# A change to a kernel

A Trainium2 kernel in raw Bass. Each change is traced through the code before it is run; then its result is given, and at the end why.

## The inputs

The reference program's inputs, by name, type and shape:

~~~text
L0_attn_hidden_states: float32 [4, 512, 256]
L0_attn_norm1_w: float32 [256]
L0_attn_in_proj_w: float32 [256, 1288]
L0_attn_conv_w: float32 [768, 4]
L0_attn_conv_b: float32 [768]
L0_attn_dt_bias: float32 [8]
L0_attn_A_log: float32 [8]
L0_attn_D_param: float32 [8]
L0_attn_mixer_norm_w: float32 [512]
L0_attn_out_proj_w: float32 [512, 256]
L0_attn_norm2_w: float32 [256]
L0_attn_gate_w: float32 [256, 704]
L0_attn_up_w: float32 [256, 704]
L0_attn_down_w: float32 [704, 256]
L0_ffn_gate_w: float32 [256, 8]
L0_ffn_w1: float32 [8, 256, 896]
L0_ffn_w2: float32 [8, 896, 256]
L0_ffn_w3: float32 [8, 256, 896]
~~~

## The kernel

This version passes the check below. Parts that the changes do not touch are left out, as marked.

~~~python
from contextlib import ExitStack
import numpy as np
import concourse.bass as bass
from concourse import mybir
P = 128
SEQS, SEQ = 4, 512
TOKENS = SEQS * SEQ
CH = SEQ // P
D = 256
KD = D // P
INNER = 512
HEADS, HD = 8, 64
# ... lines 13 to 18 left out
JB = -(-INTER // P)
REST = INTER - (JB - 1) * P
assert 2 * REST == P
E, TOP = 8, 2
# ... lines 23 to 29 stand in the diff
EXPERT = 2 * KD * M + MB * D
EARLY = 2
assert EARLY % 2 == 0 and E % 2 == 0 and TILES % 2 == 1
LN_EPS, RMS_EPS = 1e-5, 1e-6
# ... lines 34 to 39 left out
AX = mybir.AxisListType.X
C_ID, C_UPTO, C_AFTER, C_BEFORE, C_ONES = 0, P, 2 * P, 3 * P, 4 * P
C_RANK = 5 * P
C_FULL = C_RANK + E
C_TILE = C_FULL + LIST + 1
C_ROW = C_TILE + TILES
# ... lines 46 to 52 stand in the diff
V_DTB = V_CB + CB
V_ALOG = V_DTB + HEADS
V_D = V_ALOG + HEADS
N_VEC = V_D + HEADS
def constants():
    c = np.zeros((P, N_CONST), np.float32)
    r = np.arange(P)
    c[:, C_ID:C_ID + P] = np.eye(P)
    c[:, C_UPTO:C_UPTO + P] = r[:, None] <= r[None, :]
    c[:, C_AFTER:C_AFTER + P] = r[:, None] > r[None, :]
    c[:, C_BEFORE:C_BEFORE + P] = r[:, None] < r[None, :]
# ... lines 64 to 70 stand in the diff
    c[:, C_POW:C_POW + 4] = -0.5
    return c
class Steps:
    def __init__(self, eng, sem, length):
        self.eng, self.sem, self.length = eng, sem, length
    def start(self, n):
        self.n, self.k = n, 0
    def then(self, ins):
        self.k += 1
        assert self.k <= self.length
        ins.then_inc(self.sem, 1)
        self.eng.wait_ge(self.sem, self.n * self.length + self.k)
    def end(self):
        assert self.k == self.length, (self.k, self.length)
def nth(n, per, k):
    return n * per + (k + 1)
def build(nc, hidden, vecs, consts, in_proj, out_proj, gate_w, up_w, down_w,
# ... lines 88 to 91 left out
    with ctx:
        def sem(name):
            return ctx.enter_context(nc.semaphore(name))
        COLS = 53200
        big = ctx.enter_context(nc.sbuf_tensor("big", [P, COLS], F32))
        at = [0]
        def cols(*shape):
            n = int(np.prod(shape))
            a = at[0]
            at[0] += n
            assert at[0] <= COLS, at[0]
            v = big[:, a:a + n]
            if len(shape) == 2:
                v = v.rearrange("p (a b) -> p a b", b=shape[1])
            if len(shape) == 3:
                v = v.rearrange("p (a b c) -> p a b c", b=shape[1], c=shape[2])
            return v
# ... lines 109 to 159 left out
        hot_token = tuple(cols(CH * TOP, E * LIST) for _ in range(SEQS))
        hot_weight = tuple(cols(CH * TOP, E * LIST) for _ in range(SEQS))
        hot_slot = tuple(cols(CH * TOP, P) for _ in range(SEQS))
        lists = cols(2 * P)
        upto_q = cols(CH * TOP, LIST + 1)
        is_q = cols(CH * TOP, LIST)
# ... lines 166 to 172 stand in the diff
        xg = cols(2, KD * P)
        xT = cols(KD, P)
        sa = cols(2, HALF)
# ... lines 176 to 178 left out
        full = cols(E, LIST)
        at[0] = max(at[0], late_end)
        cst = cols(N_CONST)
# ... lines 182 to 187 left out
        rmx, rmx2, rm1, rm2, rd, re_, rden = (cols(CH) for _ in range(7))
        slotf = tuple(cols(CH, TOP) for _ in range(SEQS))
        token = cols(CH, TOP)
# ... lines 191 to 202 stand in the diff
        wts = cols(TILES)
        gidx = cols(2).bitcast(I32)
        sidx = cols(1).bitcast(I32)
        ident = cst[:, C_ID:C_ID + P]
        tri_upto = cst[:, C_UPTO:C_UPTO + P]
        tri_after = cst[:, C_AFTER:C_AFTER + P]
        tri_before = cst[:, C_BEFORE:C_BEFORE + P]
        ones = cst[:, C_ONES:C_ONES + P]
# ... lines 211 to 216 left out
        TURN0, TURN1, DIAG, STATES, MISC = 3, 4, 5, 6, 7
# ... lines 218 to 221 left out
        def z_bank(n, t):
            return (PROJ_AT[n] + CB + t) % STREAM if n > 0 else (DIAG, STATES)[t % 2]
# ... lines 224 to 229 left out
        small_in, win_in, wout_in, wout_scaled, rest_in, x_first, x_rest = map(sem, ("small_in", "win_in", "wout_in", "wout_scaled", "rest_in", "x_first", "x_rest"))
        early_in, expert_in, zeroed, pads_out = map(sem, ("early_in", "expert_in", "zeroed", "pads_out"))
        aneg_exp, aneg_ready, run_zero, pad_zero = map(sem, ("aneg_exp", "aneg_ready", "run_zero", "pad_zero"))
        ln1_var, ln1_r, h_ready, hT_ps, hT0_taken, hT1_taken = map(sem, ("ln1_var", "ln1_r", "h_ready", "hT_ps", "hT0_taken", "hT1_taken"))
        dt_ps, dt_taken, dt_abs, dt_exp, dA_ready, dec_ps, dec_taken = map(sem, ("dt_ps", "dt_taken", "dt_abs", "dt_exp", "dA_ready", "dec_ps", "dec_taken"))
        xbc_ps, tap_done, conv_taken, xc_ready = map(sem, ("xbc_ps", "tap_done", "conv_taken", "xc_ready"))
        z_ps, z_taken = map(sem, ("z_ps", "z_taken"))
        xs_ps, xs_taken, bg_ps, bt_taken, gm_ready = map(sem, ("xs_ps", "xs_taken", "bg_ps", "bt_taken", "gm_ready"))
        cumT_taken, cums_taken, cum_out, apart_ready, decays = map(sem, ("cumT_taken", "cums_taken", "cum_out", "apart_ready", "decays"))
        cum_in = tuple(map(sem, ("cum0_in", "cum1_in", "cum2_in", "cum3_in")))
        xdt_ready, xdtd_ready, xsd_ready, em_ready = map(sem, ("xdt_ready", "xdtd_ready", "xsd_ready", "em_ready"))
        off_ps, off_scaled, y_ps, y_taken, s_ps, s_taken, y2_ready, y3_ready, y4_ready, ssy_ready, ry_ready = map(sem, ("off_ps", "off_scaled", "y_ps", "y_taken", "s_ps", "s_taken", "y2_ready", "y3_ready", "y4_ready", "ssy_ready", "ry_ready"))
        yT_ps, yT_taken, o_ps, o_taken, xh_ready, ssh_ready, rh_ready = map(sem, ("yT_ps", "yT_taken", "o_ps", "o_taken", "xh_ready", "ssh_ready", "rh_ready"))
        h2_ready, h2T_ps, h2T0_taken, h2T1_taken = map(sem, ("h2_ready", "h2T_ps", "h2T0_taken", "h2T1_taken"))
        gate_ps, gate_taken, up_ps, up_taken, down_ps, down_taken = map(sem, ("gate_ps", "gate_taken", "up_ps", "up_taken", "down_ps", "down_taken"))
        ln2_var, ln2_r, xn_ready, xn_out, x1_out = map(sem, ("ln2_var", "ln2_r", "xn_ready", "xn_out", "x1_out"))
        xnT_ps, xnT_taken, lg_ps, lg_taken = map(sem, ("xnT_ps", "xnT_taken", "lg_ps", "lg_taken"))
        route_d, route_e, sel_ready, pos_ps, pos_taken = map(sem, ("route_d", "route_e", "sel_ready", "pos_ps", "pos_taken"))
        weighed, place_ready, hot_ready, hot_placed, lists_ps, lists_taken, chosen_ready, erow_ready, recT_ps, ids_ready = map(sem, ("weighed", "place_ready", "hot_ready", "hot_placed", "lists_ps", "lists_taken", "chosen_ready", "erow_ready", "recT_ps", "ids_ready"))
        hot_step, weigh_step, top_step = map(sem, ("hot_step", "weigh_step", "top_step"))
# ... lines 250 to 256 stand in the diff
        block = ctx.enter_context(nc.Block())
        @block.sync
        def _(sp):
            xv = hidden.rearrange("(t p) d -> p t d", p=P)
            sp.dma_start(x[:, 0:CH, :], xv[:, 0:CH, :]).then_inc(x_first, 16)
            sp.dma_start(cst, consts).then_inc(small_in, 16)
            sp.dma_start(vec, vecs).then_inc(small_in, 16)
            sp.dma_start(win, in_proj.rearrange("(k p) n -> p k n", p=P)).then_inc(win_in, 16)
            sp.dma_start(wout, out_proj.rearrange("(k p) n -> p k n", p=P)).then_inc(wout_in, 16)
            sp.dma_start(x[:, CH:, :], xv[:, CH:, :]).then_inc(x_rest, 16)
            for w, full_part, half_part in ((gate_w, wgate, 0), (up_w, wup, REST)):
                w = w.rearrange("(k p) n -> p k n", p=P)
                sp.dma_start(full_part, w[:, :, 0:INTER - REST]).then_inc(rest_in, 16)
                sp.dma_start(wlast[:, :, half_part:half_part + REST], w[:, :, INTER - REST:INTER]).then_inc(rest_in, 16)
            sp.dma_start(wdown[:, 0:JB - 1, :], down_w[0:(JB - 1) * P, :].rearrange("(k p) n -> p k n", p=P)).then_inc(rest_in, 16)
            sp.dma_start(wdown[P - REST:P, JB - 1, :], down_w[(JB - 1) * P:INTER, :]).then_inc(rest_in, 16)
            sp.dma_start(wr, router_w.rearrange("(k p) n -> p k n", p=P)).then_inc(rest_in, 16)
            sp.wait_ge(zeroed, 1)
            sp.dma_start(xn_rows[TOKENS:, :], zero).then_inc(pads_out, 16)
            sp.dma_start(out[TOKENS:, :], zero).then_inc(pads_out, 16)
            def load_expert(e, done):
                a = e * EXPERT
                for w, off in ((w1, 0), (w3, KD * M)):
                    sp.dma_start(big[:, a + off:a + off + KD * M].rearrange("p (k n) -> p k n", k=KD),
                                 w[e].rearrange("(k p) n -> p k n", p=P)).then_inc(done, 16)
                sp.dma_start(big[:, a + 2 * KD * M:a + EXPERT].rearrange("p (k n) -> p k n", k=MB),
                             w2[e].rearrange("(k p) n -> p k n", p=P)).then_inc(done, 16)
            def load_next(e):
                if e > EARLY:
                    sp.wait_ge(expert_in, 48 * (e - EARLY))
                load_expert(e, expert_in)
            def spread(n):
                rows = cum_rows[n * CH * HEADS:(n + 1) * CH * HEADS, :]
                sp.wait_ge(cumT_taken, n + 1)
                sp.dma_start(rows, cumT[0:CH * HEADS, :]).then_inc(cum_out, 16)
                sp.wait_ge(cum_out, 16 * (n + 1))
                if n >= 2:
                    sp.wait_ge(y_ps, nth(n - 2, CH, CH - 1))
                for c in range(CH):
                    sp.dma_start(em[n % 2][:, c, :].unsqueeze(1),
                                 rows[c * HEADS:(c + 1) * HEADS, :].rearrange("(o h) l -> o (h l)", o=1).unsqueeze(0).to_broadcast([P, 1, HEADS * P])).then_inc(cum_in[c], 16)
            x1_rows = out[0:TOKENS, :].rearrange("(t p) d -> p t d", p=P)
            xn_tiles = xn_rows[0:TOKENS, :].rearrange("(t p) d -> p t d", p=P)
            def store_x1(n):
                q = slice(n * CH, (n + 1) * CH)
                sp.wait_ge(down_taken, nth(n, CH, CH - 1))
                sp.dma_start(x1_rows[:, q, :], x[:, q, :]).then_inc(x1_out, 16)
            def store_xn(n):
                sp.wait_ge(xn_ready, n + 1 if n < SEQS - 1 else SEQS + 1)
                sp.dma_start(xn_tiles[:, n * CH:(n + 1) * CH, :], xn).then_inc(xn_out, 16)
# ... lines 307 to 314 left out
            sp.wait_ge(y4_ready, nth(2, CH, CH - 1))
            sp.wait_ge(pads_out, 32)
# ... lines 317 to 320 left out
            sp.wait_ge(o_taken, SEQS * CH)
            sp.wait_ge(ssy_ready, SEQS * CH)
            load_next(EARLY)
            store_x1(3)
            store_xn(3)
            sp.wait_ge(x1_out, 16 * SEQS)
            sp.wait_ge(xn_out, 16 * SEQS)
# ... lines 328 to 333 stand in the diff
        def _(pe):
            mm = nc.tensor.matmul
            def transposed(out_ap, in_ap, n=P):
# ... lines 337 to 479 left out
            def out_(n, c):
# ... lines 481 to 487 left out
                elif c == 2 and n >= 2:
                    pe.wait_ge(lg_taken, n - 1)
# ... lines 490 to 505 left out
            def xnT_(n, part):
                pe.wait_ge(xn_ready, n + 1)
                if n < SEQS - 2:
                    pe.wait_ge(yT_taken, nth(n + 2, CH, part))
# ... lines 510 to 517 left out
            def logits(n, part):
                pe.wait_ge(xnT_taken, nth(n, CH // 2, part))
                if n == 2 or n == 1 and part == 0:
                    pe.wait_ge(pos_taken, n)
                else:
                    pe.wait_ge(o_taken, nth(n + 2, CH, part))
                for t in range(2):
                    to = M_LG + (part * 2 + t) * E
                    for k in range(KD):
                        last = mm(bank(MISC)[:, to:to + E], xnT[:, t * KD + k, :], wr[:, k, :], start=(k == 0), stop=(k == KD - 1))
                if part == 1:
                    last.then_inc(lg_ps, 1)
            def positions(n, ts=ALL):
                pe.wait_ge(sel_ready, n + 1)
                if n < 2:
                    pe.wait_ge(o_taken, nth(3, CH, 3 * n))
                elif n == 2:
                    pe.wait_ge(lg_taken, 3)
                else:
                    pe.wait_ge(pos_taken, n)
                s = sel[:, ts, :].rearrange("p a b -> p (a b)")
                m = (ts.stop - ts.start) * E
                to = M_CUM + ts.start * E
                mm(bank(MISC)[:, to:to + m], tri_before, s, start=True, stop=True)
                mm(bank(MISC)[:, to + CH * E:to + CH * E + m], ones, s, start=True, stop=True).then_inc(pos_ps, 1)
            def turn_half(part):
                n, ts = HALVES[part]
                pe.wait_ge(xn_ready, n + 1)
                pe.wait_ge(xnT_taken, (SEQS - 1) * (CH // 2) + part)
# ... lines 547 to 550 left out
            def half_logits(part):
                n, ts = HALVES[part]
                pe.wait_ge(xnT_taken, (SEQS - 1) * (CH // 2) + 1 + part)
                if part == 1:
                    pe.wait_ge(lg_taken, SEQS)
                for t in range(ts.start, ts.stop):
                    for k in range(KD):
                        last = mm(bank(DIAG)[:, t * E:(t + 1) * E], h2T[:, k, t * P:(t + 1) * P], wr[:, k, :],
# ... lines 559 to 567 stand in the diff
                for k in range(TOP):
                    for i, hot in enumerate((hot_token, hot_weight)):
                        last = mm(bank(STATES)[:, i * P:(i + 1) * P], hot[n][:, t * TOP + k, :], hot_slot[n][:, t * TOP + k, :],
                                  start=False, stop=(n == SEQS - 1 and t == CH - 1 and k == TOP - 1 and i == 1))
                if n == SEQS - 1 and t == CH - 1:
                    last.then_inc(lists_ps, 1)
# ... lines 574 to 580 stand in the diff
            def mlp_gate(n, j):
                if j == 0:
                    pe.wait_ge(h2T0_taken, n + 1)
                    pe.wait_ge(h2T1_taken, n + 1)
# ... lines 585 to 624 left out
            def keep_warm(bk, times):
                for _ in range(times):
                    mm(bank(bk)[:, 0:D], ident, cst[:, 0:D], start=True, stop=True)
# ... lines 628 to 788 left out
            positions(1)
            keep_warm(DIAG, WARM_LAST)
# ... lines 791 to 802 left out
            positions(2)
# ... lines 804 to 808 left out
            place_(0, 0)
            place_(0, 1)
            place_(0, 2)
# ... lines 812 to 836 stand in the diff
                    last = transposed(bank(6)[:, k * P:(k + 1) * P], xg[:, half, k * P:(k + 1) * P])
                last.then_inc(xT_ps, 1)
            def expert_of(i):
# ... lines 840 to 846 left out
            def down(i, half, e, first=False):
                if isinstance(i, int) and i == TILES - 1:
# ... lines 849 to 886 left out
            pe.wait_ge(b_taken, TILES)
# ... lines 888 to 892 left out
        def _(act):
            A = nc.scalar.activation
            act.wait_ge(small_in, 32)
            A(aneg, vec[:, V_ALOG:V_ALOG + HEADS], ACT.Exp).then_inc(aneg_exp, 1)
            def hT0(n):
                act.wait_ge(hT_ps, nth(n, 2, 0))
                A(hT[:, 0, :], bank(TURN0), ACT.Copy, scale=vec[:, V_N1:V_N1 + 1]).then_inc(hT0_taken, 1)
            def dt_e(n):
                act.wait_ge(dt_abs, n + 1)
                A(dtu, dta, ACT.Exp, scale=-1.0).then_inc(dt_exp, 1)
            def dec_e(n):
# ... lines 904 to 907 left out
                A(cumT[0:CH * HEADS, :], bank(MISC)[0:CH * HEADS, M_CUM:M_CUM + P], ACT.Copy).then_inc(cumT_taken, 1)
                A(cums.rearrange("p a b -> p (a b)"), bank(MISC)[:, M_DT + CH * HEADS:M_DT + 2 * CH * HEADS], ACT.Copy).then_inc(cums_taken, 1)
                A(dec[n % 2].rearrange("p a b c -> p (a b c)"), bank(MISC)[:, M_DT:M_DT + 3 * CH * HEADS], ACT.Exp).then_inc(dec_taken, 1)
# ... lines 911 to 915 left out
            def conv_silu(n, j):
                act.wait_ge(conv_taken, nth(n, CB, j))
                A(xc[n % 2][:, j, :], xc[n % 2][:, j, :], ACT.Silu).then_inc(xc_ready, 1)
            def decay(n, c):
                act.wait_ge(apart_ready, 2 * nth(n, CH, c))
                A(em[n % 2][:, c, :], em[n % 2][:, c, :], ACT.Exp).then_inc(decays, 1)
            def front(n, c):
# ... lines 923 to 926 left out
                A(xs, bank(TURN0), ACT.Copy).then_inc(xs_taken, 1)
            def bt_copy(n):
                act.wait_ge(bg_ps, n + 1)
                A(bt.rearrange("p a b -> p (a b)"), bank(TURN0), ACT.Copy).then_inc(bt_taken, 1)
            def x_D(n, c):
# ... lines 932 to 934 left out
                for hh in range(HEADS):
                    q = slice(hh * HD, (hh + 1) * HD)
                    last = A(xsd[:, c % 2, q], xs[:, q], ACT.Copy, scale=vec[:, V_D + hh:V_D + hh + 1])
                last.then_inc(xsd_ready, 1)
            def z_silu(n, t):
                act.wait_ge(z_ps, nth(n, CH, t))
                A(sz[n % 2][:, t, :], bank(z_bank(n, t)), ACT.Silu).then_inc(z_taken, 1)
            def yT_copy(n, c):
                act.wait_ge(yT_ps, nth(n, CH, c))
                A(yTs.rearrange("p a b -> p (a b)"), bank(TURN1), ACT.Copy).then_inc(yT_taken, 1)
            def xnT_copy(n, part):
                act.wait_ge(xnT_ps, nth(n, CH // 2, part))
                A(xnT.rearrange("p k n -> p (k n)"), bank(TURN1), ACT.Copy).then_inc(xnT_taken, 1)
            def logits_copy(n):
                act.wait_ge(lg_ps, n + 1)
                A(lg.rearrange("p a b -> p (a b)"), bank(MISC)[:, M_LG:M_LG + CH * E], ACT.Copy).then_inc(lg_taken, 1)
            def square_y(n, c):
# ... lines 952 to 954 left out
                A(junk_y, yb[:, c % 2, :], ACT.Square, accum_out=ssy[:, c:c + 1]).then_inc(ssy_ready, 1)
            def square_h(n, c):
# ... lines 957 to 959 left out
                A(junk_h, h1[:, c, :], ACT.Square, accum_out=ssh[:, c:c + 1]).then_inc(ssh_ready, 1)
            def h2T0(n):
                act.wait_ge(h2T_ps, nth(n, 2, 0))
                A(h2T[:, 0, :], bank(TURN0), ACT.Copy, scale=vec[:, V_N2:V_N2 + 1]).then_inc(h2T0_taken, 1)
            def gate(n, j):
# ... lines 965 to 968 left out
                A(sg[dst, j % 2, :], bank(gate_bank(n, j))[src, :], ACT.Silu).then_inc(gate_taken, 1)
            def half_copy(part):
                n, ts = HALVES[part]
                q = slice(ts.start * P, ts.stop * P)
                act.wait_ge(xnT_ps, (SEQS - 1) * (CH // 2) + 1 + part)
                A(h2T[:, :, q], bank(TURN0, 2).rearrange("p (k n) -> p k n", k=KD)[:, :, q], ACT.Copy).then_inc(xnT_taken, 1)
            def half_logits_copy(part):
                n, ts = HALVES[part]
# ... lines 977 to 986 stand in the diff
            def route_exp(n):
                act.wait_ge(route_d, n + 1)
                A(re_, rd, ACT.Exp).then_inc(route_e, 1)
# ... lines 990 to 1150 left out
            route_exp(1)
# ... lines 1152 to 1159 left out
            logits_copy(2)
            gate(3, 2)
            route_exp(2)
            for j in range(3, JB):
# ... lines 1164 to 1173 stand in the diff
                A(xT.rearrange("p k n -> p (k n)"), bank(6)[:, 0:D], ACT.Copy).then_inc(xT_taken, 1)
            def tile(i, prev, nxt):
                act.wait_ge(a_ps, i + 1)
                if prev:
                    act.wait_ge(b_taken, i)
                A(sa, bank(0, 2).rearrange("p (a b) -> p a b", a=2)[:, :, 0:HALF], ACT.Silu).then_inc(a_taken, 1)
# ... lines 1180 to 1183 left out
            with act.Fori(1, TILES - 1) as i:
                tile(i, True, True)
            tile(TILES - 1, True, False)
            act.wait_ge(eT_ps, 1)
            A(hTs[:, 0, 4 * P:], bank(5)[:, 0:(MB - 4) * P], ACT.Copy).then_inc(eT1_taken, 1)
        @block.vector
        def _(v):
# ... lines 1191 to 1194 left out
            ln1 = Steps(v, ln1_step, 2)
            dts_ = Steps(v, dt_step, 6 + SERIES)
            conv = Steps(v, conv_step, TAPS - 2)
# ... lines 1198 to 1206 stand in the diff
                ln1.start(n)
                for t in range(CH):
                    last = V.bn_stats(st6[:, t, :], x[:, n * CH + t, :])
# ... lines 1210 to 1215 left out
            def ln1_h(n):
                v.wait_ge(ln1_r, n + 1)
                for t in range(CH):
                    last = V.tensor_scalar(h[:, t, :], x[:, n * CH + t, :],
                                           mv[n][:, t, 0:1], rr[:, t:t + 1], ALU.subtract, ALU.mult)
# ... lines 1221 to 1224 left out
            def dt_abs_(n):
                v.wait_ge(dt_ps, nth(n, 1, 0))
                V.tensor_tensor(dtx, bank(MISC)[:, M_DT:M_DT + CH * HEADS].rearrange("p (a b) -> p a b", b=HEADS),
                                vec[:, V_DTB:V_DTB + HEADS].unsqueeze(1).to_broadcast([P, CH, HEADS]), ALU.add).then_inc(dt_taken, 1)
                v.wait_ge(dt_taken, nth(n, 1, 0))
                V.scalar_tensor_tensor(dta, dtx, -1.0, dtx, ALU.mult, ALU.max).then_inc(dt_abs, 1)
            def dt_softplus(n):
# ... lines 1232 to 1238 left out
                for k in range(SERIES - 1, 0, -1):
                    dts_.then(last)
                    last = V.scalar_tensor_tensor(dtq, dtq, 1.0 / (2 * k + 1), dts2, ALU.add, ALU.mult)
                dts_.then(last)
                V.tensor_scalar(dtl, dtx, 0.0, None, ALU.max)
                dts_.then(V.scalar_tensor_tensor(dtp, dtq, 1.0, dts, ALU.add, ALU.mult))
                dts_.then(V.scalar_tensor_tensor(dtv[n % 2], dtp, 2.0, dtl, ALU.mult, ALU.add))
                dts_.end()
                V.tensor_tensor(dA, dtv[n % 2], aneg.unsqueeze(1).to_broadcast([P, CH, HEADS]), ALU.mult).then_inc(dA_ready, 1)
# ... lines 1248 to 1269 left out
            def masked_G(n):
                v.wait_ge(bg_ps, n + 1)
                V.tensor_tensor(gm, bank(TURN1).rearrange("p (c l) -> p c l", c=CH),
                                tri_upto.unsqueeze(1).to_broadcast([P, CH, P]), ALU.mult).then_inc(gm_ready, 1)
            def scores(n, c):
                v.wait_ge(gm_ready, n + 1)
                v.wait_ge(decays, nth(n, CH, c))
                V.tensor_tensor(heads(em[n % 2][:, c, :]), heads(em[n % 2][:, c, :]),
                                gm[:, c, :].unsqueeze(1).to_broadcast([P, HEADS, P]), ALU.mult).then_inc(em_ready, 1)
            def off(n, c):
# ... lines 1280 to 1284 left out
                if c < CH - 1:
                    V.tensor_tensor(heads(st), heads(st), over_head(dec[n % 2][:, 2, c, :]), ALU.mult).then_inc(s_step, 1)
            def y_(n, c):
# ... lines 1288 to 1291 left out
                V.tensor_tensor(yz, bank(DIAG), sz[n % 2][:, c, :], ALU.mult).then_inc(y_taken, 1)
                v.wait_ge(y_taken, nth(n, CH, c))
                v.wait_ge(y3_ready, nth(n, CH, c))
                V.tensor_tensor(yb[:, c % 2, :], yb[:, c % 2, :], yz, ALU.add).then_inc(y4_ready, 1)
            def state(n, c):
# ... lines 1297 to 1299 left out
                else:
                    v.wait_ge(s_step, nth(n, CH - 2, c - 1))
                    V.tensor_tensor(st, st, bank(STATES), ALU.add).then_inc(s_taken, 1)
            def h1_(n, c):
                xt = x[:, n * CH + c, :]
                V.tensor_scalar(ab, xt, mv[n][:, c, 0:1], rs[n][:, c:c + 1], ALU.subtract, ALU.mult).then_inc(a_step, 1)
                v.wait_ge(a_step, nth(n, CH, c))
                v.wait_ge(o_ps, nth(n, CH, c))
                v.wait_ge(ry_ready, nth(n, CH, c))
                V.scalar_tensor_tensor(h1[:, c, :], bank(MISC)[:, 0:D], ry[:, c:c + 1], ab, ALU.mult, ALU.add).then_inc(o_taken, 1)
                v.wait_ge(o_taken, nth(n, CH, c))
                V.tensor_tensor(xt, xt, h1[:, c, :], ALU.add).then_inc(xh_ready, 1)
# ... lines 1312 to 1328 left out
            def xn_(n, ts=ALL, seq=None):
                v.wait_ge(ln2_r, n + 1)
                seq = n if seq is None else seq
                if seq > 0:
                    v.wait_ge(xn_out, 16 * seq)
                for t in range(ts.start, ts.stop):
                    last = V.tensor_scalar(xn[:, t, :], x[:, seq * CH + t, :],
                                           mv2[:, t, 0:1], rs2[:, t:t + 1], ALU.subtract, ALU.mult)
                last.then_inc(xn_ready, 1)
            def over_e(a, ts):
                return a[:, ts].unsqueeze(2).to_broadcast([P, ts.stop - ts.start, E])
            def over_t(a, ts):
                return a.unsqueeze(1).to_broadcast([P, ts.stop - ts.start, E])
            def pick(p, most, o, m, ts):
                top_.then(V.tensor_tensor(req[:, ts, :], p[:, ts, :], over_e(most, ts), ALU.is_equal))
                top_.then(V.tensor_tensor(rsc[:, ts, :], req[:, ts, :], over_t(cst[:, C_RANK:C_RANK + E], ts), ALU.mult))
                top_.then(V.tensor_reduce(m[:, ts], rsc[:, ts, :], AX, ALU.max))
                top_.then(V.tensor_tensor(o, rsc[:, ts, :], over_e(m, ts), ALU.is_equal))
# ... lines 1347 to 1353 stand in the diff
                seq = n if seq is None else seq
                o1, o2 = (picked[seq][:, ts, k, :] for k in range(TOP))
                top_.then(V.scalar_tensor_tensor(rq[:, ts, :], o1, LEAST, lg[:, ts, :], ALU.mult, ALU.add))
                top_.then(V.tensor_reduce(rmx2[:, ts], rq[:, ts, :], AX, ALU.max))
                pick(rq, rmx2, o2, rm2, ts)
                top_.end()
                if 0 < n < SEQS:
                    v.wait_ge(pos_ps, n)
                V.tensor_tensor(sel[:, ts, :], o1, o2, ALU.add).then_inc(sel_ready, 1)
            def route_weigh(n, ts=ALL):
                v.wait_ge(sel_ready, n + 1)
                if 0 < n < SEQS:
                    v.wait_ge(route_e, n)
                V.tensor_tensor(rd[:, ts], rmx2[:, ts], rmx[:, ts], ALU.subtract).then_inc(route_d, 1)
            def route_rec(n, ts=ALL, seq=None):
                seq = n if seq is None else seq
                v.wait_ge(route_e, n + 1)
                weigh_.start(n)
                weigh_.then(V.tensor_scalar(rden[:, ts], re_[:, ts], 1.0, None, ALU.add))
                weigh_.then(V.reciprocal(weight[seq][:, ts, 0], rden[:, ts]))
                weigh_.end()
                V.tensor_tensor(weight[seq][:, ts, 1], re_[:, ts], weight[seq][:, ts, 0], ALU.mult).then_inc(weighed, 1)
# ... lines 1376 to 1382 stand in the diff
                    last = V.tensor_tensor(run, run, bank(MISC)[:, at_ + CH * E:at_ + (CH + 1) * E], ALU.add)
                    if t < ts.stop - 1:
                        steps.then(last)
                last.then_inc(pos_taken, 1)
                v.wait_ge(pos_taken, n + 1)
                steps.then(V.tensor_tensor(picked_pos[:, ts, :, :], picked[seq][:, ts, :, :],
                                           rpos[:, ts, :].unsqueeze(2).to_broadcast([P, ts.stop - ts.start, TOP, E]), ALU.mult))
                steps.then(V.tensor_reduce(slotf[seq][:, ts, :], picked_pos[:, ts, :, :], AX, ALU.add))
                steps.end()
            def entries(a, ts):
                return a[:, ts, :].rearrange("p a b -> p (a b)")
            def route_place(n, ts=ALL, seq=None):
                seq = n if seq is None else seq
                m = (ts.stop - ts.start) * TOP
                q = slice(ts.start * TOP, ts.stop * TOP)
                firsts = cst[:, C_FULL:C_FULL + LIST + 1].unsqueeze(1).to_broadcast([P, m, LIST + 1])
                v.wait_ge(o_taken, SEQS * CH)
                v.wait_ge(ssy_ready, SEQS * CH)
                hot_.start(n)
                hot_.then(V.tensor_tensor(upto_q[:, q, :], entries(slotf[seq], ts).unsqueeze(2).to_broadcast([P, m, LIST + 1]), firsts, ALU.is_ge))
                hot_.then(V.tensor_reduce(q1[:, q], upto_q[:, q, :], AX, ALU.add))
                V.scalar_tensor_tensor(entries(place[seq], ts), q1[:, q], -float(P), entries(slotf[seq], ts), ALU.mult, ALU.add).then_inc(place_ready, 1)
            def route_block(n, ts=ALL, seq=None):
                seq = n if seq is None else seq
                m = (ts.stop - ts.start) * TOP
                q = slice(ts.start * TOP, ts.stop * TOP)
                at_ = C_TOKEN + seq * CH
                V.tensor_tensor(is_q[:, q, :], upto_q[:, q, 0:LIST], upto_q[:, q, 1:LIST + 1], ALU.subtract)
                v.wait_ge(place_ready, n + 1)
                hot_.then(V.tensor_tensor(token[:, ts, :], cst[:, at_ + ts.start:at_ + ts.stop].unsqueeze(2).to_broadcast([P, m // TOP, TOP]),
                                          place[seq][:, ts, :], ALU.subtract))
                V.tensor_tensor(token_q[:, q, :], is_q[:, q, :], entries(token, ts).unsqueeze(2).to_broadcast([P, m, LIST]), ALU.mult)
                v.wait_ge(weighed, n + 1)
                hot_.then(V.tensor_tensor(weight_q[:, q, :], is_q[:, q, :], entries(weight[seq], ts).unsqueeze(2).to_broadcast([P, m, LIST]), ALU.mult))
                hot_.end()
            def route_list(n, i, ts=ALL, seq=None):
                seq = n if seq is None else seq
                m = (ts.stop - ts.start) * TOP
                q = slice(ts.start * TOP, ts.stop * TOP)
                v.wait_ge(hot_step, 4 * (n + 1))
                V.tensor_tensor((hot_token, hot_weight)[i][seq][:, q, :].rearrange("p k (e i) -> p k e i", e=E),
                                picked[seq][:, ts, :, :].rearrange("p t k e -> p (t k) e").unsqueeze(3).to_broadcast([P, m, E, LIST]),
                                (token_q, weight_q)[i][:, q, :].unsqueeze(2).to_broadcast([P, m, E, LIST]),
                                ALU.mult).then_inc(hot_ready, 1)
            def slots(n, ts=ALL, seq=None):
                seq = n if seq is None else seq
                m = (ts.stop - ts.start) * TOP
                q = slice(ts.start * TOP, ts.stop * TOP)
                v.wait_ge(place_ready, n + 1)
# ... lines 1432 to 1453 stand in the diff
                v.wait_ge(down_ps, nth(n, CH, t))
                V.tensor_tensor(xt, xt, bank(down_bank(n, t))[:, 0:D], ALU.add).then_inc(down_taken, 1)
                v.wait_ge(down_taken, nth(n, CH, t))
                V.bn_stats(st6b[:, t, :], xt).then_inc(ln2_step, 1)
            def ln2_stats(n, ts=ALL, bns=CH, before=0):
                v.wait_ge(ln2_step, n * (CH + 1) + bns + before)
                for t in range(ts.start, ts.stop):
                    last = V.bn_aggr(mv2[:, t, :], st6b[:, t, :])
                last.then_inc(ln2_step, 1)
                v.wait_ge(ln2_step, n * (CH + 1) + bns + before + 1)
                V.tensor_scalar_add(ve2[:, ts], mv2[:, ts, 1], LN_EPS).then_inc(ln2_var, 1)
            V.memset(zero, 0.0).then_inc(zeroed, 1)
            V.memset(run, 0.0).then_inc(run_zero, 1)
# ... lines 1467 to 1637 left out
            route_rec(1)
# ... lines 1639 to 1644 left out
            xn_(2)
            route_slots(1)
# ... lines 1647 to 1650 left out
            route_pick(2)
            route_next(2)
            route_weigh(2)
            route_rec(2)
            hidden_(3, 3)
            hidden_(3, 4)
            route_slots(2)
            hidden_(3, 5)
            route_place(0)
            route_block(0)
            slots(0)
            route_list(0, 0)
            route_list(0, 1)
            route_place(1)
            route_block(1)
            slots(1)
            route_list(1, 0)
            route_list(1, 1)
            route_place(2)
            route_block(2)
            slots(2)
            route_list(2, 0)
            route_list(2, 1)
            for part, (n, ts) in enumerate(HALVES):
                for t in range(ts.start, ts.stop):
                    add_mlp(3, t)
# ... lines 1677 to 1700 stand in the diff
                    for c in range(P // SQ):
                        last = V.transpose(hTs[c * SQ:(c + 1) * SQ, half, :].rearrange("p (j t) -> p j t", j=MB)[:, :, q * SQ:(q + 1) * SQ],
                                           ha[q * SQ:(q + 1) * SQ, :, c * SQ:(c + 1) * SQ])
# ... lines 1704 to 1709 left out
            def tile(i, half, prev, second=False):
# ... lines 1711 to 1716 left out
                if isinstance(i, int) and i == TILES - 1:
# ... lines 1718 to 1726 left out
            with v.Fori(1, TILES // 2) as pair:
                for half in range(2):
                    tile(pair * 2 + half, half, True)
            tile(TILES - 1, 0, True)
            weigh(TILES - 1)
        @block.gpsimd
        def _(g):
            G = nc.gpsimd
            idle = cols(8)
            def pass_wait(k):
                G.tensor_tensor(idle[:, k:k + 1], half[:, 0:1], half[:, 0:1], ALU.add)
            half = cst[:, C_POW:C_POW + 4]
            g_ln1 = Steps(g, pool_ln1, 4)
# ... lines 1740 to 1743 left out
            def ln1_scale(n):
# ... lines 1745 to 1749 left out
                G.tensor_scalar(t4a, t4b, 1.0, RMS_EPS, ALU.mult, ALU.add).then_inc(pool_rh, 1)
# ... lines 1751 to 1762 left out
            def plus_x_D(n, c):
                g.wait_ge(xsd_ready, nth(n, CH, c))
                g.wait_ge(off_scaled, nth(n, CH - 1, c - 1))
                G.tensor_tensor(yb[:, c % 2, :], yb[:, c % 2, :], xsd[:, c % 2, :], ALU.add).then_inc(y2_ready, 1)
# ... lines 1767 to 1777 left out
            def scale_y(n, c):
                g.wait_ge(ssy_ready, nth(n, CH, c))
                G.tensor_scalar(vy[:, c:c + 1], ssy[:, c:c + 1], 1.0 / INNER, RMS_EPS, ALU.mult, ALU.add).then_inc(pool_ry, 1)
                g.wait_ge(pool_ry, nth(n, CH + 1, c))
                G.tensor_tensor(ry[:, c:c + 1], vy[:, c:c + 1], half[:, 0:1], ALU.pow).then_inc(ry_ready, 1)
            def scale_h(n):
                g.wait_ge(ssh_ready, nth(n, CH, CH - 1))
                G.tensor_scalar(vh, ssh, 1.0 / D, RMS_EPS, ALU.mult, ALU.add).then_inc(pool_ry, 1)
# ... lines 1786 to 1843 left out
            def add_rows(i, first=False):
# ... lines 1845 to 1851 left out
                G.indirect_dma_start(out, bass.IndirectOffsetOnAxis(ap=sidx, axis=0), ys, None,
                                     compute_op=ALU.add, bounds_check=TOKENS + P - 1, oob_is_err=True).then_inc(y_added, 16)
            g.wait_ge(ids_ready, 1)
# ... lines 1855 to 1875 left out
            g.wait_ge(y_added, 16 * TILES)
# ... lines 1877 to 1904 left out
~~~

## The check

Each version is built for the chip and then run in the instruction-level simulator with its race detector on. The run must end, and the outputs must be finite and agree with the reference within bounds. A version can fail by a data race, a semaphore race, a deadlock, NaN or inf, wrong values, a read of memory that it has not written, or a refusal by the build. The simulator fills memory that was never written with NaN and refuses most reads of bytes that still belong to an earlier tile. The race detector takes semaphore waits and drains, with what follows from them, as order. Queue order serves between TensorE's matmuls and transposes, except in the row-tile case below; on another engine it does not order a compute instruction's write after an earlier compute instruction's read, whatever the distance. It also counts as data races, when nothing orders them, two engines on one PSUM bank and 32-partition quadrant, reads included; two matmuls from different row tiles of one tiling mode into one bank and quadrant; and two Pool instructions in which different Q7 cores both read or both write the same 16 partitions, the cores being counted from each operand's start partition. A wait on an engine's compute instruction covers its earlier compute instructions. Most reads of SBUF or PSUM bytes last written under another tensor's name are refused, padding included.

## Change 1, to the kernel above

~~~diff
--- before.py
+++ after.py
@@ -23,7 +23,7 @@
 M = 896
 MB = M // P
 SQ = 32
-WARM_START, WARM_LAST, WARM_ROWS = 5, 8, 4
+WARM_START, WARM_LAST, WARM_ROWS = 5, 8, 8
 HALF = M // 2
 TILES = TOKENS * TOP // P + E - 1
 LIST = TOKENS // P
@@ -46,7 +46,9 @@
 C_TOKEN = C_ROW + 1
 C_POW = C_TOKEN + SEQS * CH
 C_SLOT = C_POW + 4
-N_CONST = C_SLOT + P
+C_MINE = C_SLOT + P
+C_FIRST = C_MINE + E
+N_CONST = C_FIRST + 1
 V_N1, V_MN, V_N2 = 0, KD, KD + 4
 V_CW = V_N2 + KD
 V_CB = V_CW + CB * TAPS
@@ -64,7 +66,9 @@
     c[:, C_ONES:C_ONES + P] = 1.0
     c[:, C_RANK:C_RANK + E] = E - np.arange(E)
     c[:, C_FULL:C_FULL + LIST + 1] = P * np.arange(LIST + 1)
-    c[:, C_TILE:C_TILE + TILES] = np.arange(TILES)
+    c[:, C_TILE:C_TILE + TILES] = np.arange(TILES)[None, :] - (r % LIST)[:, None]
+    c[:, C_MINE:C_MINE + E] = r[:, None] // LIST == np.arange(E)[None, :]
+    c[:, C_FIRST] = np.where(r % LIST == 0, -1, P * (r % LIST))
     c[:, C_ROW] = r
     c[:, C_TOKEN:C_TOKEN + SEQS * CH] = r[:, None] + P * np.arange(SEQS * CH) - TOKENS - P
     c[:, C_SLOT:C_SLOT + P] = np.arange(P) - P
@@ -166,7 +170,6 @@
         token_q = cols(CH * TOP, LIST)
         weight_q = cols(CH * TOP, LIST)
         ge_row = cols(TILES, E - 1)
-        gn_row = cols(TILES, E - 1)
         assert at[0] <= SOON * EXPERT
         at[0] = E * EXPERT
         moe_small = at[0]
@@ -191,12 +194,14 @@
         weight = tuple(cols(CH, TOP) for _ in range(SEQS))
         place = tuple(cols(CH, TOP) for _ in range(SEQS))
         q1 = cols(CH * TOP)
-        run = cols(E)
+        counts = cols(2, E)
+        run, starts = counts[:, 0, :], counts[:, 1, :]
+        counts_of = cols(2, E)
+        mine = cols(2)
+        used = cols(1)
         nt = cols(E)
         upto = cols(E)
         erowf = cols(TILES)
-        scolf = cols(TILES)
-        rowf = cols(TILES)
         chosen = cols(TILES)
         erow = cols(TILES).bitcast(I32)
         ids = cols(TILES).bitcast(I32)
@@ -250,7 +255,7 @@
         gidx_ready, sidx_ready, xT_ps, xT_taken = map(sem, ("gidx_ready", "sidx_ready", "xT_ps", "xT_taken"))
         xg_in = tuple(map(sem, ("xg0_in", "xg1_in")))
         a_ps, a_taken, b_ps, b_taken, hT_turned, yd_ps, yd_taken, y_added, eT_ps, eT0_taken, eT1_taken = map(sem, ("a_ps", "a_taken", "b_ps", "b_taken", "hT_turned", "yd_ps", "yd_taken", "y_added", "eT_ps", "eT0_taken", "eT1_taken"))
-        ln1_step, dt_step, conv_step, s_step, a_step, ln2_step, route_step, half_step, table_step = map(sem, ("ln1_step", "dt_step", "conv_step", "s_step", "a_step", "ln2_step", "route_step", "half_step", "table_step"))
+        ln1_step, dt_step, conv_step, s_step, a_step, ln2_step, route_step, table_step = map(sem, ("ln1_step", "dt_step", "conv_step", "s_step", "a_step", "ln2_step", "route_step", "table_step"))
         pool_ln1, pool_ry, pool_rh = map(sem, ("pool_ln1", "pool_ry", "pool_rh"))
         ALL = slice(0, CH)
         HALVES = ((SEQS - 1, slice(0, CH // 2)), (SEQS, slice(CH // 2, CH)))
@@ -328,6 +333,7 @@
             sp.wait_ge(lg_ps, SEQS + 1)
             for half in range(2):
                 sp.wait_ge(xg_in[half], 16)
+            sp.wait_ge(erow_ready, 1)
             for e in range(EARLY + 1, E):
                 load_next(e)
         @block.tensor
@@ -559,9 +565,8 @@
                                   start=(k == 0), stop=(k == KD - 1))
                 last.then_inc(lg_ps, 1)
             def place_(n, t):
-                part = n if t < HALVES[0][1].stop or n < SEQS - 1 else SEQS
-                pe.wait_ge(hot_placed, part + 1)
-                pe.wait_ge(hot_ready, 2 * (part + 1))
+                pe.wait_ge(hot_placed, n + 1)
+                pe.wait_ge(hot_ready, 2 * (n + 1))
                 if n == 0 and t == 0:
                     pe.wait_ge(off_scaled, SEQS * (CH - 1))
                     mm(bank(STATES)[:, 0:2 * P], ident[0:P - REST, :], hid[0:P - REST, JB - 1, 0:2 * P], start=True, stop=False)
@@ -574,7 +579,7 @@
             def choose():
                 pe.wait_ge(lists_taken, 1)
                 pe.wait_ge(chosen_ready, 1)
-                pe.wait_ge(pos_taken, SEQS + 1)
+                pe.wait_ge(pos_taken, SEQS)
                 for i in range(2):
                     last = mm(bank(MISC)[:, i * TILES:(i + 1) * TILES], lists[:, i * P:(i + 1) * P], chosen, start=True, stop=True)
                 last.then_inc(recT_ps, 1)
@@ -812,25 +817,24 @@
             place_(0, 3)
             turn_half(1)
             half_logits(1)
+            positions(3)
             place_(1, 0)
             place_(1, 1)
             place_(1, 2)
             place_(1, 3)
-            positions(3, HALVES[0][1])
             place_(2, 0)
             place_(2, 1)
             place_(2, 2)
             place_(2, 3)
-            positions(4, HALVES[1][1])
             place_(3, 0)
             place_(3, 1)
             place_(3, 2)
             place_(3, 3)
             choose()
+            pe.wait_ge(ids_ready, 1)
+            keep_warm(DIAG, WARM_ROWS)
             pe.wait_ge(erow_ready, 1)
-            pe.wait_ge(ids_ready, 1)
             pe.wait_ge(early_in, 48 * EARLY)
-            keep_warm(DIAG, WARM_ROWS)
             def xT_(pair, half):
                 pe.wait_ge(xg_in[half], 16 * (pair + 1))
                 for k in range(KD):
@@ -977,10 +981,6 @@
                 act.wait_ge(lg_ps, n + 1)
                 act.wait_ge(sel_ready, SEQS - 1)
                 A(lg[:, ts, :].rearrange("p a b -> p (a b)"), bank(DIAG)[:, ts.start * E:ts.stop * E], ACT.Copy).then_inc(lg_taken, 1)
-            def half_exp(part):
-                n, ts = HALVES[part]
-                act.wait_ge(route_d, n + 1)
-                A(re_[:, ts], rd[:, ts], ACT.Exp).then_inc(route_e, 1)
             def lists_copy():
                 act.wait_ge(lists_ps, 1)
                 A(lists, bank(STATES)[:, 0:2 * P], ACT.Copy).then_inc(lists_taken, 1)
@@ -1164,10 +1164,9 @@
                 gate(3, j)
             half_copy(0)
             half_logits_copy(0)
-            half_exp(0)
             half_copy(1)
             half_logits_copy(1)
-            half_exp(1)
+            route_exp(SEQS - 1)
             lists_copy()
             def xT_copy(i):
                 act.wait_ge(xT_ps, i + 1)
@@ -1198,9 +1197,8 @@
             top_ = Steps(v, top_step, 11)
             weigh_ = Steps(v, weigh_step, 2)
             rt_ = Steps(v, route_step, CH + 1)
-            half_rt = Steps(v, half_step, CH // 2 + 1)
             hot_ = Steps(v, hot_step, 4)
-            tab = Steps(v, table_step, 9)
+            tab = Steps(v, table_step, 10)
             def ln1_stats(n):
                 if n == 1:
                     v.wait_ge(x_rest, 16)
@@ -1347,7 +1345,7 @@
             def route_pick(n, ts=ALL, seq=None):
                 seq = n if seq is None else seq
                 top_.start(n)
-                v.wait_ge(lg_taken, n + 1)
+                v.wait_ge(lg_taken, n + 1 if n < SEQS - 1 else SEQS + 1)
                 top_.then(V.tensor_reduce(rmx[:, ts], lg[:, ts, :], AX, ALU.max))
                 pick(lg, rmx, picked[seq][:, ts, 0, :], rm1, ts)
             def route_next(n, ts=ALL, seq=None):
@@ -1376,7 +1374,7 @@
             def route_slots(n, ts=ALL, seq=None, steps=rt_):
                 seq = n if seq is None else seq
                 v.wait_ge(pos_ps, n + 1)
-                steps.start(n if n < SEQS - 1 else n - (SEQS - 1))
+                steps.start(n)
                 for t in range(ts.start, ts.stop):
                     at_ = M_CUM + t * E
                     V.tensor_tensor(rpos[:, t, :], bank(MISC)[:, at_:at_ + E], run, ALU.add)
@@ -1432,22 +1430,23 @@
                 V.tensor_tensor(hot_slot[seq][:, q, :], cst[:, C_SLOT:C_SLOT + P].unsqueeze(1).to_broadcast([P, m, P]),
                                 entries(place[seq], ts).unsqueeze(2).to_broadcast([P, m, P]), ALU.is_equal).then_inc(hot_placed, 1)
             def table():
-                v.wait_ge(pos_taken, SEQS + 1)
+                v.wait_ge(pos_taken, SEQS)
                 tab.start(0)
                 tab.then(V.tensor_tensor(full, run.unsqueeze(2).to_broadcast([P, E, LIST]),
                                          cst[:, C_FULL:C_FULL + LIST].unsqueeze(1).to_broadcast([P, E, LIST]), ALU.is_gt))
                 tab.then(V.tensor_reduce(nt, full, AX, ALU.add))
                 tab.then(V.tensor_scalar(nt, nt, 1.0, None, ALU.max))
                 tab.then(V.tensor_tensor_scan(upto, ones[:, 0:E], nt, 0.0, ALU.mult, ALU.add))
-                tab.then(V.tensor_tensor(ge_row, upto[:, 0:E - 1].unsqueeze(1).to_broadcast([P, TILES, E - 1]),
-                                         cst[:, C_TILE:C_TILE + TILES].unsqueeze(2).to_broadcast([P, TILES, E - 1]), ALU.is_le))
-                V.tensor_tensor(gn_row, ge_row, nt[:, 0:E - 1].unsqueeze(1).to_broadcast([P, TILES, E - 1]), ALU.mult)
-                tab.then(V.tensor_reduce(erowf, ge_row, AX, ALU.add))
-                tab.then(V.tensor_reduce(scolf, gn_row, AX, ALU.add))
-                tab.then(V.scalar_tensor_tensor(rowf, erowf, float(LIST), cst[:, C_TILE:C_TILE + TILES], ALU.mult, ALU.add))
-                tab.then(V.tensor_tensor(rowf, rowf, scolf, ALU.subtract))
+                tab.then(V.tensor_tensor(starts, upto, nt, ALU.subtract))
+                tab.then(V.tensor_tensor(counts_of, counts, cst[:, C_MINE:C_MINE + E].unsqueeze(1).to_broadcast([P, 2, E]), ALU.mult))
+                tab.then(V.tensor_reduce(mine, counts_of, AX, ALU.add))
+                tab.then(V.tensor_scalar(used, mine[:, 0:1], cst[:, C_FIRST:C_FIRST + 1], None, ALU.is_gt))
+                V.tensor_scalar(chosen, cst[:, C_TILE:C_TILE + TILES], mine[:, 1:2], used, ALU.is_equal, ALU.mult).then_inc(chosen_ready, 1)
+            def experts():
+                tab.then(V.tensor_tensor(ge_row[0:1, :, :], upto[0:1, 0:E - 1].unsqueeze(1).to_broadcast([1, TILES, E - 1]),
+                                         cst[0:1, C_TILE:C_TILE + TILES].unsqueeze(2).to_broadcast([1, TILES, E - 1]), ALU.is_le))
+                tab.then(V.tensor_reduce(erowf[0:1, :], ge_row[0:1, :, :], AX, ALU.add))
                 tab.end()
-                V.tensor_scalar(chosen, rowf, cst[:, C_ROW:C_ROW + 1], None, ALU.is_equal).then_inc(chosen_ready, 1)
                 V.tensor_copy(erow[0:1, :], erowf[0:1, :]).then_inc(erow_ready, 1)
             def add_mlp(n, t):
                 xt = x[:, n * CH + t, :]
@@ -1677,24 +1676,23 @@
                     if t == CH - 2:
                         xn_(3, HALVES[0][1], 3)
                 ln2_stats(3, ts, ts.stop, part)
-            for n, ts in HALVES:
-                if n < SEQS:
-                    xn_(SEQS, HALVES[1][1], SEQS - 1)
-                route_pick(n, ts, SEQS - 1)
-                route_next(n, ts, SEQS - 1)
-                route_weigh(n, ts)
-                route_rec(n, ts, SEQS - 1)
-                route_slots(n, ts, SEQS - 1, half_rt)
-                route_place(n, ts, SEQS - 1)
-                route_block(n, ts, SEQS - 1)
-                slots(n, ts, SEQS - 1)
-                route_list(n, 0, ts, SEQS - 1)
-                route_list(n, 1, ts, SEQS - 1)
+            xn_(SEQS, HALVES[1][1], SEQS - 1)
+            route_pick(3)
+            route_next(3)
+            route_weigh(3)
+            route_rec(3)
+            route_slots(3)
+            route_place(3)
+            route_block(3)
+            slots(3)
+            route_list(3, 0)
+            route_list(3, 1)
             table()
             v.wait_ge(recT_ps, 1)
             V.tensor_scalar(ids, bank(MISC)[:, 0:TILES], cst[:, C_ROW:C_ROW + 1], float(TOKENS), ALU.add, ALU.add)
             V.tensor_copy(wts, bank(MISC)[:, TILES:2 * TILES]).then_inc(ids_ready, 1)
             v.wait_ge(ids_ready, 1)
+            experts()
             def turned(i, half):
                 v.wait_ge(b_taken, i + 1)
                 for q in range(P // SQ):
~~~

### Trace

1. The diff, hunk by hunk.
- `WARM_ROWS` goes from 4 to 8.
- Constants gain `C_MINE` (8 columns) and `C_FIRST` (1). `C_TILE` becomes tile minus `r % LIST`.
- `gn_row`, `scolf` and `rowf` go. `counts`, `counts_of`, `mine` and `used` come, and `run` and `starts` are views of `counts`.
- `half_step` goes. SP gains a wait on `erow_ready`.
- `place_` counts by `n`. `choose` and `table` wait for `pos_taken` at `SEQS`.
- PE issues one `positions(3)`, and warms up before its `erow_ready` wait.
- ACT replaces two `half_exp` calls by `route_exp(3)`.
- DVE routes sequence 3 once, in full. `tab` has length 10. `chosen` is computed per row, and `experts()` follows `ids_ready`.

2. Space and constants. Columns added: `counts` over the old `run` 8, `counts_of` 16, `mine` 2, `used` 1, constants 9, in all 36. Removed above `moe_small`: 39 + 39 = 78. The net is -42 columns, so the `COLS` assert stays met. `ge_row` keeps its start, since only the buffer after it went.

3. Logits of sequence 3. Is `lg_taken` 5 reachable? `logits_copy(0..2)` give 3, and the two half copies give 4 and 5. PE `half_logits(1)` waits for 4 only. ACT's second half copy waits for `lg_ps` 5 and `sel_ready` 3, and no longer sits behind the `route_d` wait of `half_exp(0)`. DVE issues `xn_(SEQS, ...)` before `route_pick(3)`, so `xn_ready` reaches 5 and `turn_half(1)` goes on. No cycle exists. `sel_ready` 3 also follows the last reads of `lg` by `route_next(2)`, because the `top_` steps cover them.

4. `positions(3)`. PE waits for `sel_ready` 4 and `pos_taken` 3. `sel_ready` 4 comes from `route_next(3)`, which needs `lg_taken` 5 from `half_logits(1)`, issued earlier on PE. `route_next(3)` waits for `pos_ps` 3, given by `positions(2)`. The matmuls write MISC columns from `M_CUM`, 32 wide, and 32 more. Can another engine be in MISC? `logits_copy(2)` ended before `lg_taken` 3, and `route_slots(2)` ended its bank reads at `pos_taken` 3. Both precede the write, which closes the bank question.

5. `route_slots(3)`. `rt_.start(3)` counts from 15. Three `steps.then(last)` for t = 0, 1, 2, one multiply and one reduce make 5, the length `CH + 1`, so the waits are for 16 to 20. The first three sequences supplied 15. `pos_taken` rises to 4, matching `choose` and `table`. The half version's fifth increment is gone and no printed line waits for 5.

6. The exponential. `route_weigh(3)` waits for `sel_ready` 4 and `route_e` 3, then writes `rd` and makes `route_d` 4. `route_exp(3)` waits for 4 and makes `route_e` 4, for which `route_rec(3)` waits. Does ACT overwrite `re_` while `route_rec(2)` reads it? That last read increments `weighed` to 3, and `route_block(2)` waits for `weighed` 3 on DVE long before `route_weigh(3)`. It is ordered.

7. Other Steps counters. `top_.start(3)` starts at 33 with 11 steps. `weigh_` starts at 6 with 2. `hot_` starts at 12 with 2 + 2, and `route_list(3, i)` waits for 16. `token_q` and `weight_q` were read by `route_list(2, ...)`, and later DVE waits cover those reads before `route_block(3)` writes them.

8. `place_(3, t)` waits for `hot_placed` 4 and `hot_ready` 8. `slots` is called four times and `route_list` eight. Every slice is now 0:8 of sequence 3 before t = 0 is used. `lists_ps` still comes from (3, 3), so the STATES read by ACT is ordered.

9. Values of `chosen`. Row p holds list i = p % 16 of expert e = p // 16. `mine[:, 0]` is the count of e, and `mine[:, 1]` is `upto - nt`, the first tile of e. `used` is count > 128i, or count > -1 for i = 0, which agrees with `nt` having a minimum of 1. `chosen` is (tile - i == start) * used. Take count 300: nt 3, and i = 0, 1, 2 are used, with i = 3 failing 300 > 384. Count 0: row i = 0 is chosen and its list is zero, giving pad row `TOKENS + r`. Tiles past the total pick nothing, so their record is zero, again a pad. Old and new agree in effect.

10. Steps of `table`: full, nt, the maximum, upto, starts, counts_of, mine and used make 8, and `experts` adds 2, so `tab.end()` finds 10. Every read follows the wait for its writer: `counts_of` reads `run`, final at `pos_taken` 4, and `starts`, step 5. `mine[:, 1:2]` and `used` are both fp32 [P, 1] scalars, and the Trainium skill's page "VectorE: DVE Perf Modes" asks two such scalars to share a dtype. All operands are SBUF at partition 0. `mine` is a [P, 2] result of a [P, 2, 8] reduction, shape-correct.

11. `experts()` uses partition 0, where `r % LIST` is 0, so `C_TILE` there is the plain tile number. `ge_row[0:1]` and `erowf[0:1]` are written before they are read, and `erow[0:1]` is all that was written before.

12. The late `ge_row` write. It lies in the region that expert loads overwrite. Can SP load over it? `xg_in` only needs `ids_ready`, which now precedes `experts()`. The new `sp.wait_ge(erow_ready, 1)` precedes experts 3 to 7 and follows both accesses of `ge_row`. Expert 2 and the early loads are not ordered after the table even in the passing code, and `ge_row` did not move, so it cannot lie there. SP's wait depends on DVE only, which depends on `recT_ps`; no cycle forms.

13. PE tail. `choose` writes MISC after `pos_taken` 4, `lists_taken` and `chosen_ready`. DVE reads MISC after `recT_ps`. `keep_warm(DIAG, 8)` follows `ids_ready`, well after ACT's last DIAG read at `lg_taken` 5, and touches neither MISC nor `ge_row`. The wait for `erow_ready` still precedes the expert matmuls. The lines of `expert_of` are left out. An engine reading `erow` behind `ids_ready` alone would be exposed, but no printed line does so.

14. Weighing. Counters, table arithmetic, banks and buffer reuse all close. The riskiest new access is the `ge_row` write in `experts()` against the expert loads, closed by `sp.wait_ge(erow_ready, 1)`. The forecast is that the version passes, with a small remainder for omitted users of `erow`.

Verdict before the run: it passes the check (chance of passing: 90 in 100).

### Result

The version passed the check.

## Why change 1 passed

A near version failed with a data race:

~~~text
RaceCondition: Single-core race (core 0)
WRITE(big) without proper synchronization with prior op READ(big) which is DVE instruction #735, but this WRITE is only synchronized with DVE instructions through #733. The current op is SDMA packets on HWDGE queue of SP (qSPDynamicHW) engines 0,1,2,3,4,5,6,7,8,9,10,11,12,13,14,15 (#59 on engine 0).
Prior Instruction I-4660 : DVE TensorReduce wait:S[table_step]>=9 out=[dt.float32@big_set+52507:[[53200, 1], [1, 39]]] in=[dt.float32@big_set+29192:[[53200, 1], [7, 39], [1, 7]]] op=AluOpType.add axis=AxisListType.X  update:S[table_step]++1
[cut]
~~~

From that version to this one:

~~~diff
--- before.py
+++ after.py
@@ -334,4 +334,5 @@
             for half in range(2):
                 sp.wait_ge(xg_in[half], 16)
+            sp.wait_ge(erow_ready, 1)
             for e in range(EARLY + 1, E):
                 load_next(e)
~~~

The weak place is `ge_row`. It lies in `big` where experts are loaded later. Before the change its reads came before `chosen`, so a chain through `chosen_ready`, `recT_ps` and `ids_ready` ordered them before the gathers that SP awaits as `xg_in`. The gather lines are left out.

The change moves the `ge_row` write and reduce into `experts()`, after `ids_ready`, so `xg_in` no longer covers them. `sp.wait_ge(erow_ready, 1)` before `for e in range(EARLY + 1, E)` restores the order. `erow_ready` comes from the copy after `tab.end()`, and `tab.then` has waited for both accesses.

The near version lacks that wait alone. Its message names a DVE TensorReduce waiting for `table_step` 9, input at column 29192, shape 39 by 7: the `erowf` reduce of `ge_row`. SP was ordered only through DVE #733, while the reduce is #735. `EXPERT` is 5376 columns, so 29192 falls in expert 5 (26880 to 32255), which makes its load the likely writer.

The deciding rule is in the check and message: a DMA write needs a chain of semaphore waits or drains from an engine's earlier compute read of the same bytes. The counts of the restructured routing also agree with its waits: `pos_taken` 4, `route_e` 4, `lg_taken` 5 and ten `tab` steps.

On a chip. No chip run of this version is shown, and a pass in the simulator leaves that open.

The trace in hindsight. The forecast was right. Step 12 decided it: it found the late `ge_row` access, saw that `xg_in` needs only `ids_ready`, and closed it with the `erow_ready` wait, which the near run confirms. The space net of -42 columns, `rt_` waits 16 to 20, `hot_step` 16 and 8 + 2 table steps all recount. Step 12 rested on gather lines left out, and inferred from the earlier code that `ge_row` lies outside experts 0 to 2; column 29192 bears that out. Step 13 left `expert_of` open, and the pass settles that doubt for the simulator.

To carry over. When work on a scratch buffer is moved past the semaphore that released later DMA loads into the same bytes, check that those loads now wait for a signal raised after the moved accesses.
